# A change to a kernel

A Trainium2 kernel in raw Bass. Each change is traced through the code before it is run; then its result is given, and at the end why.

## The inputs

From the reference program:

~~~python
kernel_name = 'mk_seq_preln_d1_jaxref_r8_c0f7f3'
~~~

The reference program's inputs, by name, type and shape:

~~~text
L0_attn_x: float32 [4, 512, 128]
L0_attn_W_rvk: float32 [384, 128]
L0_attn_W_out: float32 [128, 128]
L0_attn_time_decay: float32 [128]
L0_attn_time_first: float32 [128]
L0_ffn_Wqkv: float32 [6, 128, 3072]
L0_ffn_q_scale: float32 [6, 64]
L0_ffn_k_scale: float32 [6, 64]
L0_ffn_Wo: float32 [6, 1024, 128]
L0_ffn_ln_g: float32 [6, 128]
L0_ffn_ln_b: float32 [6, 128]
L0_ffn_W1: float32 [6, 128, 682]
L0_ffn_b1: float32 [6, 682]
L0_ffn_W2: float32 [6, 341, 128]
L0_ffn_b2: float32 [6, 128]
~~~

## The kernel

This version passes the check below. Parts that the changes do not touch are left out, as marked.

~~~python
from contextlib import ExitStack
import numpy as np
import concourse.bass as bass
from concourse import mybir
F32 = mybir.dt.float32
F32R = mybir.dt.float32r
BF16 = mybir.dt.bfloat16
I32 = mybir.dt.int32
ALU = mybir.AluOpType
ACT = mybir.ActivationFunctionType
AX = mybir.AxisListType
P = 128
BATCH, SEQ = 4, 512
DEPTH, HEADS, DH, WINDOW = 6, 16, 64, 32
INNER = HEADS * DH
NBLK = SEQ // P
NWIN = P // WINDOW
ITEMS = DEPTH * BATCH
BLOCKS = ITEMS * NBLK
# ... lines 20 to 24 left out
PAIRS = HEADS // 2
DIM_INNER = int(P * 4 * 2 / 3)
HID = [P, P, DIM_INNER - 2 * P]
NHID = len(HID)
# ... lines 29 to 32 left out
def shape_constants():
    ident = np.eye(P, dtype=np.float32)
    center = (np.eye(P) - 1.0 / P).astype(np.float32)
    half = np.arange(0, DH, 2, dtype=np.float32)
    inv_freq = (1.0 / np.float32(10000.0) ** (half / np.float32(DH))).astype(np.float32)
    t = np.arange(SEQ, dtype=np.float32)
    freqs = t[:, None] * inv_freq[None, :]
    base = (half + np.float32(0.4 * DH)) / np.float32(1.4 * DH)
    power = (t - SEQ // 2) / np.float32(WINDOW // 2)
# ... lines 42 to 58 left out
    return {"ident": ident, "center": center, "rot": rot,
            "mask": np.ascontiguousarray(mask.astype(np.float32))}
def need(eng, sem, value, most=None):
    value = value if most is None else min(value, most)
    if value > 0:
        eng.wait_ge(sem, value)
# ... lines 65 to 72 left out
class SplitWeights:
    SLOTS = 8
    def __init__(self, sb, sem):
        self.raw = sb("w_raw", [P, 2, CHUNK])
        self.hi, self.lo = sb("w_hi", [P, self.SLOTS, CHUNK], F32R), sb("w_lo", [P, self.SLOTS, CHUNK], F32R)
# ... lines 78 to 82 left out
    def load(self, sp, w_qkv, layer, c):
        need(sp, self.raw_used, W_CHUNKS * layer + c - 1)
        columns = slice(WEIGHT_ORDER[c] * CHUNK, (WEIGHT_ORDER[c] + 1) * CHUNK)
        sp.dma_start(self.raw[:, c % 2, :], w_qkv[layer, :, columns]).then_inc(self.raw_loaded[c % 2], 16)
    def split(self, pool, layer, c):
        n = self.slot(layer, c)
        pool.wait_ge(self.raw_loaded[c % 2], 16 * (W_CHUNKS // 2) * layer + 16 * (c // 2 + 1))
        pool.tensor_scalar(self.hi[:, n, :], self.raw[:, c % 2, :], 1.0, 0.0, ALU.mult, ALU.add).then_inc(self.hi_ready, 1)
        pool.wait_ge(self.hi_ready, W_CHUNKS * layer + c + 1)
        pool.tensor_tensor(self.lo[:, n, :], self.raw[:, c % 2, :], self.hi[:, n, :].bitcast(F32),
                           ALU.subtract).then_inc(self.raw_used, 1)
# ... lines 94 to 98 left out
def load_rows(sp, qk_rows, q_scale, k_scale, layer, loaded):
    h = DH // 2
    for kind, src in ((0, q_scale), (2, k_scale)):
        rows, swap = qk_rows[:, layer % 2, kind, :], qk_rows[:, layer % 2, kind + 1, :]
        for dst, lo, hi in ((rows, 0, DH), (swap[:, 0:h], h, DH), (swap[:, h:DH], 0, h)):
            sp.dma_start(dst, src[layer:layer + 1, lo:hi].to_broadcast([P, hi - lo])).then_inc(loaded, 16)
def build(nc, x, w_rvk, w_out, time_decay, time_first, w_qkv, q_scale, k_scale, w_o, ln_g, ln_b,
          w_1, b_1, w_2, b_2, ident_in, center_in, rot_in, mask_in, out):
    x_res_dram = nc.dram_tensor("x_res_scratch", (P, BATCH, SEQ), F32, kind="Internal").ap()
    with ExitStack() as whole:
        def sb(name, shape, dt=F32, ctx=whole):
            return ctx.enter_context(nc.sbuf_tensor(name, shape, dt))
# ... lines 111 to 113 left out
        wide = whole.enter_context(nc.psum_tensor("wide", [P, 2, 512], F32))
        bank += [wide[:, 0, :], wide[:, 1, :]]
        ident = sb("ident", [P, P])
        center = sb("center", [P, P])
        mean_col = sb("mean_col", [P, 1])
        x_state = sb("x_state", [P, BATCH, SEQ])
# ... lines 120 to 126 left out
        time_mixing(nc, weights, w_qkv, bank, x, w_rvk, w_out, time_decay, time_first, q_scale, k_scale,
                    ln_g, ln_b, b_1, b_2, ident_in, center_in, rot_in, mask_in, ident, center,
                    mean_col, x_state, vecs, qk_rows, rot, mask_bf, ident_bf, x_res_dram)
        transformer(nc, bank, wide, weights, w_qkv, q_scale, k_scale, w_o, w_1, w_2, ident, center, mean_col, x_state, vecs,
                    qk_rows, rot, mask_bf, ident_bf, (B1_UP, B1_GATE, B2, LN_G, LN_B), x_res_dram, out)
def time_mixing(nc, weights, w_qkv, bank, x, w_rvk, w_out, time_decay, time_first, q_scale, k_scale,
                ln_g, ln_b, b_1, b_2, ident_in, center_in, rot_in, mask_in, ident, center,
# ... lines 134 to 136 left out
    with ExitStack() as ctx:
        def sb(name, shape, dt=F32):
            return ctx.enter_context(nc.sbuf_tensor("mix_" + name, shape, dt))
# ... lines 140 to 151 left out
        xn_t, x_t = sb("xn_t", [P, 2, SEQ]), sb("x_t", [P, BATCH, SEQ])
        k_s, v_s, er = sb("k_s", [P, 2, SEQ]), sb("v_s", [P, 2, SEQ]), sb("er", [P, 2, SEQ])
        pp, aa, bb = (sb(name, [P, 2, SEQ + 1]) for name in ("pp", "aa", "bb"))
        xd, yd, e1, e2, f1, f2, rwkv, x_res, xc, xsq = (sb(name, [P, 2, SEQ]) for name in (
            "xd", "yd", "e1", "e2", "f1", "f2", "rwkv", "x_res", "xc", "xsq"))
        e2v, f1a, f2v, f1b, num, den, rden = (sb(name, [P, SEQ]) for name in (
# ... lines 158 to 179 left out
        def _(sp):
# ... lines 181 to 184 left out
            sp.dma_start(ident[:], ident_in).then_inc(loaded_w, 16)
# ... lines 186 to 200 left out
            for part in range(2):
                for j in range(NHID):
                    lo, c = part * DIM_INNER + j * P, part * NHID + j
                    sp.dma_start(vec_rows[DEPTH * c:DEPTH * (c + 1), 0:HID[j]],
                                 b_1[:, lo:lo + HID[j]]).then_inc(loaded_v, 16)
# ... lines 206 to 215 left out
        def _(pool):
            seq = Chain(pool, pool_seq)
            def newton(b):
# ... lines 219 to 222 left out
                for n in range(3):
                    seq(pool.tensor_tensor(s, v_, y, ALU.mult))
                    seq(pool.tensor_tensor(s, s, y, ALU.mult))
                    seq(pool.tensor_scalar(s, s, -0.5, 1.5, ALU.mult, ALU.add))
# ... lines 227 to 238 left out
        def _(dve):
            seq = Chain(dve, dve_seq)
            def root(v_, y, s, w, signal=None):
                seq(dve.tensor_scalar(y.bitcast(I32), v_.bitcast(I32), -0.5, float(0x5F3759DF), ALU.mult, ALU.add))
                seq(dve.tensor_tensor(s, v_, y, ALU.mult))
                seq(dve.tensor_tensor(w, s, y, ALU.mult))
                seq(dve.scalar_tensor_tensor(s, w, -10.0 / 3.0, w, ALU.add, ALU.mult))
                seq(dve.scalar_tensor_tensor(y, s, 5.0, y, ALU.add, ALU.mult))
                seq(dve.tensor_tensor(s, v_, y, ALU.mult))
                seq(dve.scalar_tensor_tensor(w, s, -27.0 / 1024.0, y, ALU.mult, ALU.mult))
                last = dve.scalar_tensor_tensor(y, w, 9.0 / 16.0, y, ALU.add, ALU.mult)
# ... lines 250 to 253 left out
            def statistics(lo, hi):
                for j in range(lo, hi):
                    dve.bn_stats(stats[:, j, :], x_nat[:, j, :]).then_inc(dve_seq, 1)
                seq.count += hi - lo
                dve.wait_ge(dve_seq, seq.count)
                for j in range(lo, hi):
                    dve.bn_aggr(mv[:, j, :], stats[:, j, :]).then_inc(dve_seq, 1)
                seq.count += hi - lo
                dve.wait_ge(dve_seq, seq.count)
                seq(dve.tensor_scalar(var[:, lo:hi], mv[:, lo:hi, 1], EPS, None, ALU.add))
                root(var[:, lo:hi], rstd[:, lo:hi], root_s[:, lo:hi], root_w[:, lo:hi])
            def layer_norm(b):
                if not real(b):
                    return
                for j in range(b * NBLK, (b + 1) * NBLK):
                    dve.tensor_scalar(xn[:, j, :], x_nat[:, j, :], mv[:, j, 0:1],
                                      rstd[:, j:j + 1], ALU.subtract, ALU.mult).then_inc(xn_ready, 1)
            def scan_maximum(b):
# ... lines 272 to 275 left out
                dve.tensor_tensor_scan(pp[:, p, 1:], w_neg[:].to_broadcast([P, SEQ]), k_s[:, p],
                                       NEG_BIG, ALU.add, ALU.max).then_inc(pp_ready, 1)
                dve.wait_ge(pp_ready, b + 1)
                need(dve, e1_ready, b - 1)
                dve.scalar_tensor_tensor(xd[:, p], pp[:, p, 0:SEQ], w_neg[:], k_s[:, p], ALU.add,
                                         ALU.subtract).then_inc(xd_ready, 1)
                need(dve, f1_ready, b - 1)
                dve.scalar_tensor_tensor(yd[:, p], k_s[:, p], first[:], pp[:, p, 0:SEQ], ALU.add,
                                         ALU.subtract).then_inc(yd_ready, 1)
            def scan_state(b):
# ... lines 286 to 290 left out
                dve.tensor_tensor_scan(bb[:, p, 1:], e1[:, p], e2[:, p], 0.0, ALU.mult, ALU.add).then_inc(bb_ready, 1)
                dve.wait_ge(e2v_ready, b + 1)
                dve.tensor_tensor_scan(aa[:, p, 1:], e1[:, p], e2v[:], 0.0, ALU.mult, ALU.add).then_inc(aa_ready, 1)
            def weigh_output(b):
# ... lines 295 to 299 left out
                dve.tensor_tensor(f1b[:], f1[:, p], bb[:, p, 0:SEQ], ALU.mult).then_inc(f1b_ready, 1)
                dve.wait_ge(aa_ready, b + 1)
                dve.tensor_tensor(f1a[:], f1[:, p], aa[:, p, 0:SEQ], ALU.mult).then_inc(f1a_ready, 1)
                dve.wait_ge(f1b_ready, b + 1)
                dve.tensor_tensor(den[:], f1b[:], f2[:, p], ALU.add).then_inc(den_ready, 1)
                dve.wait_ge(f1a_ready, b + 1)
                dve.wait_ge(f2v_ready, b + 1)
                dve.tensor_tensor(num[:], f1a[:], f2v[:], ALU.add).then_inc(num_ready, 1)
                dve.wait_ge(er_ready, b + 1)
                dve.wait_ge(den_ready, b + 1)
                dve.scalar_tensor_tensor(den[:], er[:, p], 1.0, den[:], ALU.add, ALU.mult).then_inc(den2_ready, 1)
# ... lines 311 to 317 left out
            def residual(b):
# ... lines 319 to 325 left out
                dve.tensor_tensor(x_res[:, p], bank[5][:], x_t[:, b], ALU.add).then_inc(res_ready, 1)
            def seed(b):
# ... lines 328 to 332 left out
                seq(dve.tensor_scalar(var2[:, p], bank[7][:, 0:NBLK], EPS, None, ALU.add))
                dve.tensor_scalar(rstd2[:, p].bitcast(I32), var2[:, p].bitcast(I32), -0.5, float(0x5F3759DF),
                                  ALU.mult, ALU.add).then_inc(seeded, 1)
# ... lines 336 to 369 left out
            seq(dve.tensor_scalar(var2[:, p], bank[7][:, 0:NBLK], EPS, None, ALU.add))
# ... lines 371 to 374 left out
        def _(act):
            def take_x(b):
# ... lines 377 to 380 left out
                act.copy(xn_t[:, b % 2], bank[0][:]).then_inc(xt_evac, 1)
                act.wait_ge(xt_ready, 2 * b + 2)
                act.copy(x_t[:, b], bank[1][:]).then_inc(xt_evac, 1)
            def take_k(b):
# ... lines 385 to 388 left out
                act.copy(k_s[:, b % 2], bank[2][:]).then_inc(k_evac, 1)
            def take_vr(b):
# ... lines 391 to 394 left out
                act.copy(v_s[:, b % 2], bank[3][:]).then_inc(v_evac, 1)
# ... lines 396 to 418 left out
            def take_centred(b):
# ... lines 420 to 425 left out
                act.copy(xc[:, p], bank[6][:]).then_inc(cen_evac, 1)
# ... lines 427 to 429 left out
            act.copy(w_rvk_t[:].rearrange("p j c -> p (j c)"), bank[7][:, 0:3 * P]).then_inc(w_t_evac, 1)
# ... lines 431 to 438 left out
            act.copy(w_out_t[:], bank[7][:, 3 * P:4 * P]).then_inc(w_t_evac, 1)
            act.copy(ident_bf[:], ident[:]).then_inc(bf_ready, 1)
            act.wait_ge(loaded_t, 16 * N_TABLE_LOADS)
            act.copy(mask_bf[:].rearrange("p a c -> p (a c)"), mask_f[:].rearrange("p a c -> p (a c)")).then_inc(bf_ready, 1)
# ... lines 443 to 449 left out
            act.copy(vecs[:].rearrange("p c l -> p (c l)"), bank[1][:, 0:N_VEC]).then_inc(v_copied, 1)
# ... lines 451 to 454 left out
        def _(pe):
            def turn_x(b):
# ... lines 457 to 460 left out
                for j in range(NBLK):
                    mm = pe.transpose(bank[0][:, j * P:(j + 1) * P], xn[:, b * NBLK + j, :], ident[:])
# ... lines 463 to 465 left out
                for j in range(NBLK):
                    mm = pe.transpose(bank[1][:, j * P:(j + 1) * P], x_nat[:, b * NBLK + j, :], ident[:])
# ... lines 468 to 494 left out
            def widen(b):
# ... lines 496 to 499 left out
                for j in range(NBLK):
                    mm = pe.transpose(bank[6][:, j * P:(j + 1) * P],
                                      rstd2[:, b % 2, j:j + 1].to_broadcast([P, P]), ident[:])
                mm.then_inc(bc_ready, 1)
            pe.wait_ge(loaded_w, 32)
            for j in range(3):
                mm = pe.transpose(bank[7][:, j * P:(j + 1) * P], w_rvk_nat[:, j, :], ident[:])
            mm.then_inc(w_t_ready, 1)
            turn_x(0)
            pe.wait_ge(w_t_evac, 1)
            project(0)
            turn_x(1)
            project(1)
            pe.wait_ge(loaded_o, 32)
            pe.transpose(bank[7][:, 3 * P:4 * P], w_out_nat[:], ident[:]).then_inc(w_t_ready, 1)
            pe.wait_ge(w_t_evac, 2)
            for b in range(BATCH):
                turn_x(b + 2)
                project(b + 2)
                centre(b - 1)
                output(b)
                widen(b - 1)
            pe.wait_ge(xt_evac, 2 * BATCH)
            pe.wait_ge(loaded_v, 16 * (3 + 2 * NHID))
            pe.transpose(bank[1][:, 0:N_VEC], vec_rows[:], ident[0:N_VEC, 0:N_VEC]).then_inc(v_turned, 1)
            centre(BATCH - 1)
            widen(BATCH - 1)
def transformer(nc, bank, wide, weights, w_qkv, q_scale, k_scale, w_o, w_1, w_2, ident, center, mean_col, x_state, vecs, qk_rows,
                rot, mask_bf, ident_bf, vec_at, x_res_dram, out):
    B1_UP, B1_GATE, B2, LN_G, LN_B = vec_at
    V0, Q0, Q1, K0, K1, V1 = range(6)
    QK_OF = {Q0: 0, Q1: 1, K0: 2, K1: 3}
    TAIL_STEPS = 10
# ... lines 533 to 539 stand in the diff
            return ctx.enter_context(nc.sbuf_tensor(name, shape, dt))
        def sem(name):
# ... lines 542 to 548 stand in the diff
        qk_sin = sb("qk_sin", [P, SINES, CHUNK])
        squares = sb("squares", [P, 2, CHUNK])
        norm2, root_t, root_w = (sb(name, [P, NORMS + NBLK]) for name in ("norm2", "root_t", "root_w"))
        rnorm = sb("rnorm", [P, 2, NORMS + NBLK])
        q_t = sb("q_t", [P, PAIRS, P])
        k_t = sb("k_t", [P, PAIRS, PAD + SEQ])
        v = sb("v", [P, NBLK, 2, HEADS, DH + 1])
        probs = sb("probs", [P, 2, 2, 512])
        row_max = sb("row_max", [P, 2, HPC])
        p_t = sb("p_t", [P, 2, 4, P])
        row_sum = sb("row_sum", [P, 2, 2, 4])
        o = sb("o", [P, 2, 2, 4, DH])
        o_t = sb("o_t", [P, 2, PAIRS, P])
        w_o_s = sb("w_o_s", [P, 2, PAIRS, P])
        w_2_s = sb("w_2_s", [P, NHID, P])
        w_1_hi, w_1_lo = sb("w_1_hi", [P, 2 * NHID, P], F32R), sb("w_1_lo", [P, 2 * NHID, P], F32R)
        xn_hi, xn_lo = sb("xn_hi", [P, SEQ], F32R), sb("xn_lo", [P, SEQ], F32R)
        x1, xs2, hidden = sb("x1", [P, 2, SEQ]), sb("xs2", [P, SEQ]), sb("hidden", [P, NHID, SEQ])
        xc = xn = sb("xc_xn", [P, SEQ])
        xsq = gated = sb("xsq_gated", [P, SEQ])
        x_res, o_nat = weights.raw[:, 0, :], weights.raw[:, 1, :].rearrange("p (j c) -> p j c", c=P)
        x_res_loaded, x1_full, out_turned, out_taken = sem("x_res_loaded"), sem("x1_full"), sem("out_turned"), sem("out_taken")
        out_stored = sem("out_stored")
        w_o_loaded, w_1_loaded, w_2_loaded = sem("w_o_loaded"), sem("w_1_loaded"), sem("w_2_loaded")
        w_1_rounded, w_1_split, rows_loaded, xn_copied = sem("w_1_rounded"), sem("w_1_split"), sem("rows_loaded"), sem("xn_copied")
        v_moved = sems("v_moved", NBLK)
        projected, qk_turned, scored, p_turned = sems("projected", 6), sems("qk_turned", 4), sem("scored"), sems("p_turned", 2)
        weighed, o_turned, wo_done = sems("weighed", 2), sems("o_turned", 2), sem("wo_done")
        centred, var_done, rstd_wide = sem("centred"), sem("var_done"), sem("rstd_wide")
        gate_ready, up_ready, y_ready = sem("gate_ready"), sem("up_ready"), sem("y_ready")
# ... lines 579 to 582 left out
        dve_seq, constants_ready = sem("dve_seq"), sem("constants_ready")
        v_taken, squared, qk_taken = sems("v_taken", 2), sems("squared", 4), sems("qk_taken", 4)
        exp_done, p_taken, o_taken = sems("exp_done", 2), sems("p_taken", 2), sems("o_taken", 2)
        xs_copied, xs2_ready, cen_taken = sem("xs_copied"), sem("xs2_ready"), sem("cen_taken")
        xn_ready, gelu_done = sem("xn_ready"), sem("gelu_done")
        added, normed, xs_ready = sems("added", 4), sems("normed", 4), sem("xs_ready")
        raw_used, tables_ready = weights.raw_used, weights.tables_ready
        def live(g):
            return 0 <= g < BLOCKS
# ... lines 592 to 597 left out
        def batch_slot(item):
            return x_state[:, item % BATCH, :]
        def root_count(g):
            return g + 1 if live(g) else BLOCKS + 1
# ... lines 602 to 605 left out
        def _(sp):
            def move_v(g):
# ... lines 608 to 612 left out
                sp.dma_start(v[PAD:P, t, 0, :, :], v[0:P - PAD, t, 1, :, :]).then_inc(v_moved[t], 16)
                if t > 0:
                    sp.dma_start(v[0:PAD, t, 0, :, :], v[P - PAD:P, t - 1, 1, :, :]).then_inc(v_moved[t], 16)
# ... lines 616 to 638 left out
            load_w_o(0)
            load_w_2(0)
            for step in range(STEPS):
                item, t = divmod(step, NBLK)
                layer = layer_of(item + 1)
                if (item + 1) % BATCH == 0 and layer < DEPTH and t >= NBLK - 2:
                    if t == NBLK - 2:
                        load_w_o(layer)
                    if t == NBLK - 1:
                        weights.load(sp, w_qkv, layer, 4)
                move_v(step)
                if (item + 1) % BATCH == 0 and layer < DEPTH and t == NBLK - 1:
                    weights.load(sp, w_qkv, layer, 5)
                if item % BATCH == 0 and item < ITEMS and t == 2:
                    load_w_1(layer_of(item))
                    if layer_of(item) + 1 < DEPTH:
                        load_rows(sp, qk_rows, q_scale, k_scale, layer_of(item) + 1, rows_loaded)
                if item % BATCH == 2 and layer_of(item) + 1 < DEPTH and t == 0:
                    sp.wait_ge(w_1_split, 4 * (layer_of(item) + 1))
                    for c in range(2):
                        weights.load(sp, w_qkv, layer_of(item) + 1, c)
                if item % BATCH == 3 and layer_of(item) + 1 < DEPTH and t == 1:
                    for c in range(2, 4):
                        weights.load(sp, w_qkv, layer_of(item) + 1, c)
                if t == 2:
                    load_x_res(item - 1)
                    store(item - 2)
                if item % BATCH == 1 and 1 <= layer_of(item) < DEPTH and t == 2:
                    load_w_2(layer_of(item))
            sp.wait_ge(out_stored, 16 * BATCH)
        @block.gpsimd
        def _(pool):
# ... lines 671 to 680 stand in the diff
                pool.wait_ge(rotated[c], g + 1)
                pool.tensor_tensor(qk[:, g % 2, c, :], qk[:, g % 2, c, :], qk_sin[:, (QK_CHUNKS * g + c) % SINES, :], ALU.add).then_inc(added[c], 1)
            def normalise(g, c):
                if not live(g):
                    return
                pool.wait_ge(rooted, g + 1)
                pool.wait_ge(added[c], g + 1)
                view = qk[:, g % 2, c, :].rearrange("p (h d) -> p h d", d=DH)
                pool.tensor_tensor(view, view, rnorm[:, g % 2, c * HPC:(c + 1) * HPC].unsqueeze(2)
                                   .to_broadcast([P, HPC, DH]), ALU.mult).then_inc(normed[c], 1)
            def split_xn(m):
                if not real(m):
                    return
                pool.wait_ge(xn_copied, 2 * (m + 1))
                pool.tensor_tensor(xn_lo[:], xn[:], xn_hi[:].bitcast(F32), ALU.subtract).then_inc(xn_ready, 1)
            def add_first_residual(m):
                if not last(m):
                    return
                b = m % BATCH
                pool.wait_ge(x_res_loaded, 16 * (b + 1))
                pool.wait_ge(xs2_ready, 2 * (m + 1))
                pool.tensor_tensor(x1[:, m % 2, :], x1[:, m % 2, :], x_res, ALU.add).then_inc(x1_full, 1)
            split_tokens(0, 0)
            split_tokens(0, 1)
            for step in range(STEPS):
                item, t = divmod(step, NBLK)
                layer = layer_of(item)
                middle = item % BATCH == 2 and layer + 1 < DEPTH
                ending = item % BATCH == BATCH - 1 and layer + 1 < DEPTH and t == NBLK - 1
                opening = item % BATCH == 0 and 0 < layer < DEPTH and t == 0
                def split_w_1(layer, part):
                    raw = weights.raw[:].rearrange("p a c -> p (a c)")[:, part * DIM_INNER:(part + 1) * DIM_INNER]
                    whole, j = (NHID - 1) * P, part * NHID
                    pieces = ((raw[:, 0:whole].rearrange("p (j c) -> p j c", c=P), slice(j, j + NHID - 1), slice(0, P)),
                              (raw[:, whole:].unsqueeze(1), slice(j + NHID - 1, j + NHID), slice(0, DIM_INNER - whole)))
                    pool.wait_ge(w_1_loaded, 16 * (layer + 1))
                    need(pool, up_ready, NHID * BATCH * layer)
                    for n, (src, tiles, cols) in enumerate(pieces):
                        count = 4 * layer + 2 * part + n + 1
                        pool.tensor_scalar(w_1_hi[:, tiles, cols], src, 1.0, 0.0, ALU.mult, ALU.add).then_inc(w_1_rounded, 1)
                        pool.wait_ge(w_1_rounded, count)
                        pool.tensor_tensor(w_1_lo[:, tiles, cols], src, w_1_hi[:, tiles, cols].bitcast(F32),
                                           ALU.subtract).then_inc(w_1_split, 1)
                def split_weights(layer, c):
                    if c < 2:
                        need(pool, projected[K1 + c], BATCH * NBLK * (layer - 1))
                    else:
                        pool.wait_ge(projected[c - 2], BATCH * NBLK * layer)
                    weights.split(pool, layer, c)
                normalise(step - 1, 3)
                add(step - 1, 2)
                if opening:
                    split_weights(layer, K1)
                normalise(step - 1, 0)
                if item % BATCH == 1 and item < ITEMS and t >= 2:
                    split_w_1(layer, t - 2)
                if ending:
                    split_weights(layer + 1, Q1)
                add(step, 0)
                if opening:
                    split_weights(layer, V1)
                normalise(step - 1, 2)
                if t == 0:
                    split_xn(item - 2)
                add(step, 1)
                if ending:
                    split_weights(layer + 1, K0)
                if t == NBLK - 1:
                    split_tokens(item + 1, 0)
                if t == 0 and item > 0:
                    split_tokens(item, 1)
                normalise(step - 1, 1)
                if t == 0:
                    add_first_residual(item - 2)
                add(step, 3)
                if middle and t == 0:
                    pool.wait_ge(rows_loaded, 16 * 6 * (layer + 1))
                    weights.make_tables(pool, layer + 1, qk_rows, rot)
                if middle and t in (2, 3):
                    split_weights(layer + 1, t - 2)
# ... lines 761 to 768 stand in the diff
            dve.memset(v[:, :, 1, :, DH:DH + 1], 1.0).then_inc(constants_ready, 1)
            dve.wait_ge(constants_ready, N_CONST)
            def rotate(g, c):
                if not live(g):
                    return
                item, t = divmod(g, NBLK)
                layer, kind, src = layer_of(item), 2 * (c // 2), bank_of(Q0 + c)
                if t == 0:
                    dve.wait_ge(tables_ready, 4 * (layer + 1))
                def table(k):
                    return tables[:, layer % 2, k, t, :]
                dve.wait_ge(projected[Q0 + c], g + 1)
                need(dve, qk_turned[c], g - 1)
                dve.tensor_tensor(qk[:, g % 2, c, :].rearrange("p (h d) -> p h d", d=DH),
                                  src[:].rearrange("p (h d) -> p h d", d=DH),
                                  table(kind).unsqueeze(1).to_broadcast([P, HPC, DH]),
                                  ALU.mult).then_inc(dve_seq, 1)
                seq.count += 1
                old = QK_CHUNKS * g + c - SINES
                need(dve, added[old % QK_CHUNKS], old // QK_CHUNKS + 1)
                dve.tensor_tensor(
                    qk_sin[:, (old + SINES) % SINES, :].rearrange("p (h a d) -> p h a d", a=2, d=DH // 2),
                    src[:].rearrange("p (h a d) -> p h a d", a=2, d=DH // 2)[:, :, ::-1, :],
                    table(kind + 1).rearrange("p (a d) -> p a d", a=2).unsqueeze(1)
                    .to_broadcast([P, HPC, 2, DH // 2]), ALU.mult).then_inc(rotated[c], 1)
            def sum_squares(g, c):
                if not live(g):
                    return
                dve.wait_ge(squared[c], g + 1)
                dve.tensor_reduce(norm2[:, c * HPC:(c + 1) * HPC],
                                  squares[:, c % 2, :].rearrange("p (h d) -> p h d", d=DH),
                                  AX.X, ALU.add).then_inc(summed[c], 1)
            def root(g):
# ... lines 802 to 805 left out
                cols = slice(0 if live(g) else NORMS, NORMS + NBLK if with_var else NORMS)
                x, y = norm2[:, cols], rnorm[:, g % 2, cols]
                s, w = root_t[:, cols], root_w[:, cols]
# ... lines 809 to 815 left out
                seq(dve.tensor_scalar(y.bitcast(I32), x.bitcast(I32), -0.5, float(0x5F3759DF), ALU.mult, ALU.add))
                seq(dve.tensor_tensor(s, x, y, ALU.mult))
                seq(dve.tensor_tensor(w, s, y, ALU.mult))
                seq(dve.scalar_tensor_tensor(s, w, -10.0 / 3.0, w, ALU.add, ALU.mult))
                seq(dve.scalar_tensor_tensor(y, s, 5.0, y, ALU.add, ALU.mult))
                seq(dve.tensor_tensor(s, x, y, ALU.mult))
                seq(dve.scalar_tensor_tensor(w, s, -27.0 / 1024.0, y, ALU.mult, ALU.mult))
                dve.scalar_tensor_tensor(y, w, 9.0 / 16.0, y, ALU.add, ALU.mult).then_inc(rooted, 1)
# ... lines 824 to 829 left out
            def shift(g, r):
# ... lines 831 to 834 left out
                dve.tensor_tensor(probs[:, g % 2, r, :].rearrange("p (s k) -> p s k", k=2 * WINDOW),
                                  bank[4 + r][:].rearrange("p (s k) -> p s k", k=2 * WINDOW),
                                  row_max[:, r, :].unsqueeze(2).to_broadcast([P, HPC, 2 * WINDOW]),
                                  ALU.subtract).then_inc(shifted[r], 1)
            def normalise(g, m):
                if not live(g):
                    return
                sums = wide[:, :, 0:4 * (DH + 1)].rearrange("p w (s d) -> p w s d", d=DH + 1)
                dve.wait_ge(weighed[m], 2 * (g + 1))
                dve.reciprocal(row_sum[:, m, :, :].unsqueeze(3), sums[:, :, :, DH:DH + 1]).then_inc(inverted[m], 1)
                dve.wait_ge(inverted[m], g + 1)
                need(dve, o_turned[m], g)
                dve.tensor_tensor(o[:, m, :, :, :], sums[:, :, :, 0:DH],
                                  row_sum[:, m, :, :].unsqueeze(3).to_broadcast([P, 2, 4, DH]),
                                  ALU.mult).then_inc(o_normed[m], 1)
            def residual(g):
# ... lines 851 to 853 left out
                cols = slice(P * t, P * (t + 1))
                dve.wait_ge(wo_done, g + 1)
                dve.tensor_tensor(x1[:, item % 2, cols], bank[4][:, 0:P], batch_slot(item)[:, cols],
                                  ALU.add).then_inc(x1_done, 1)
            def take_var(m):
# ... lines 859 to 861 left out
                dve.tensor_scalar(norm2[:, NORMS:], bank[4][:, 0:NBLK], EPS, None, ALU.add).then_inc(var_taken, 1)
# ... lines 863 to 870 left out
            def gate(m, j):
# ... lines 872 to 877 left out
                dve.scalar_tensor_tensor(hidden[0:n, j, :], bank[4][0:n, :],
                                         vecs[0:n, B1_UP + j, layer_of(m):layer_of(m) + 1],
                                         gated[0:n, :], ALU.add, ALU.mult).then_inc(hidden_ready, 1)
            def finish_item(m):
# ... lines 882 to 887 left out
                dve.scalar_tensor_tensor(batch_slot(m), bank[5][:], vecs[:, B2, layer_of(m):layer_of(m) + 1],
                                         x1[:, m % 2, :], ALU.add, ALU.add).then_inc(x2_done, 1)
# ... lines 890 to 895 left out
                if t == 0:
                    scale_xn(item - 2)
                if t == 1:
                    gate(item - 2, 2)
                normalise(step - 3, 1)
                rotate(step, 1)
                maximum(step - 2, 0)
                maximum(step - 2, 1)
                shift(step - 2, 0)
                sum_squares(step, 0)
                shift(step - 2, 1)
                rotate(step, 2)
                residual(step - 3)
                sum_squares(step, 1)
                rotate(step, 3)
                if t == 0:
                    gate(item - 2, 0)
                if t == 3:
                    take_var(item - 1)
                sum_squares(step, 2)
                if t == 1:
                    finish_item(item - 2)
                sum_squares(step, 3)
                normalise(step - 2, 0)
        @block.scalar
        def _(act):
            half = P // 2
            def shift_tokens(item, part):
                if not real(item):
# ... lines 925 to 938 stand in the diff
                item, t = divmod(g, NBLK)
                c = (V0, V1)[n]
                act.wait_ge(projected[c], g + 1)
                need(act, weighed[1], 2 * (g - NBLK + 1))
                if item > 0 and t + 1 < NBLK:
                    act.wait_ge(v_moved[t + 1], 32 * item)
                act.copy(v[:, t, 1, n * HPC:(n + 1) * HPC, 0:DH],
                         bank_of(c)[:].rearrange("p (h d) -> p h d", d=DH)).then_inc(v_taken[n], 1)
            def square(g, c):
                if not live(g):
                    return
                act.wait_ge(rotated[c], g + 1)
                need(act, summed[(c + 2) % 4], g + 1 if c >= 2 else g)
                act.activation(squares[:, c % 2, :], bank_of(Q0 + c)[:], ACT.Square).then_inc(squared[c], 1)
            def take_qk(g, c):
                if not live(g):
                    return
                t = g % NBLK
                act.wait_ge(qk_turned[c], g + 1)
                need(act, scored, 2 * g)
                pairs = slice(4 * (c % 2), 4 * (c % 2) + 4)
                dst = q_t[:, pairs, :] if c < 2 else k_t[:, pairs, PAD + P * t:PAD + P * (t + 1)]
                act.copy(dst, bank[2 + c % 2][:].rearrange("p (h d) -> p h d", d=P)).then_inc(qk_taken[c], 1)
            def exponentiate(g, r):
                if not live(g):
                    return
                act.wait_ge(shifted[r], g + 1)
                act.activation(probs[:, g % 2, r, :], probs[:, g % 2, r, :], ACT.Exp, scale=QK_SCALE).then_inc(exp_done[r], 1)
            def take_probs(g, r):
# ... lines 968 to 971 left out
                act.copy(p_t[:, r, :, :], bank[2 + r][:].rearrange("p (s q) -> p s q", q=P)).then_inc(p_taken[r], 1)
            def take_o(g, m):
# ... lines 974 to 978 left out
                act.copy(dst[:, :, m, :, :],
                         bank[2 + m][:].rearrange("p (w a q) -> p w a q", w=2, q=WINDOW)).then_inc(o_taken[m], 1)
            def shift_tail(m):
# ... lines 982 to 985 left out
                act.copy(xs2[0:half, :], x1[0:half, m % 2, :]).then_inc(xs2_ready, 1)
                act.copy(xs2[half:P, 1:SEQ], x1[half:P, m % 2, 0:SEQ - 1]).then_inc(xs2_ready, 1)
            def take_centred(m):
# ... lines 989 to 994 left out
                act.copy(xc[:], bank[5][:]).then_inc(cen_taken, 1)
# ... lines 996 to 1013 left out
            def take_out(m):
# ... lines 1015 to 1019 left out
                act.copy(o_nat.rearrange("p j c -> p (j c)"), bank[5][:]).then_inc(out_taken, 1)
            act.wait_ge(constants_ready, N_CONST)
# ... lines 1022 to 1036 left out
                if t == 0:
                    bias_xn(item - 2)
                if t == 3:
                    take_centred(item - 1)
                square(step, 0)
                take_o(step - 3, 0)
                square(step, 1)
                take_o(step - 3, 1)
                exponentiate(step - 2, 0)
                take_qk(step - 1, 3)
                exponentiate(step - 2, 1)
                if t == 0 and item > 0:
                    shift_tokens(item, 1)
                square(step, 2)
                take_probs(step - 2, 0)
                take_probs(step - 2, 1)
                if t == 2:
                    take_out(item - 2)
                if t == 0:
                    gelu(item - 2, 0)
                square(step, 3)
                take_qk(step - 1, 2)
                take_v(step, 1)
        @block.tensor
        def _(pe):
            def project(g, c):
                if not live(g):
                    return
                item, t = divmod(g, NBLK)
# ... lines 1066 to 1072 stand in the diff
                    need(pe, squared[3], g)
                if c == Q0:
                    need(pe, v_taken[1], g)
                if c == Q1:
                    pe.wait_ge(v_taken[0], g + 1)
                if c >= K0:
                    pe.wait_ge(squared[c - 2 - Q0], g + 1)
                l_hi, l_lo = xs_hi[:, P * t:P * (t + 1)], xs_lo[:, P * t:P * (t + 1)]
                n = weights.slot(layer_of(item), c)
                pe.matmul(bank_of(c)[:], l_hi, w_hi[:, n, :], start=True, stop=False)
                pe.matmul(bank_of(c)[:], l_hi, w_lo[:, n, :], start=False, stop=False)
                pe.matmul(bank_of(c)[:], l_lo, w_hi[:, n, :], start=False, stop=True).then_inc(projected[c], 1)
            def turn_qk(g, c, before, value):
                if not live(g):
                    return
                pe.wait_ge(normed[c], g + 1)
                need(pe, before, value)
                for j in range(4):
                    mm = pe.transpose(bank[2 + c % 2][:, j * P:(j + 1) * P],
                                      qk[:, g % 2, c, j * P:(j + 1) * P], ident[:])
                mm.then_inc(qk_turned[c], 1)
            def score(g, step):
                if not live(g):
                    return
                item, t = divmod(step, NBLK)
                for c in range(QK_CHUNKS):
                    pe.wait_ge(qk_taken[c], g + 1)
                need(pe, x1_done, g - 1)
                need(pe, shifted[0], g)
# ... lines 1102 to 1115 left out
                for s in range(2):
                    for place in range(NWIN):
                        w = 2 * (place % 2) + place // 2
                        col = (NWIN * s + place) * 2 * WINDOW
                        for h in range(4):
                            pair = 4 * s + h
                            for r in range(2):
                                row = slice(DH * r, DH * (r + 1))
                                mm = pe.matmul(bank[4 + r][WINDOW * h:WINDOW * (h + 1), col:col + 2 * WINDOW],
                                               q_t[row, pair, WINDOW * w:WINDOW * (w + 1)],
                                               k_t[row, pair, tok + WINDOW * w:tok + WINDOW * w + 2 * WINDOW],
# ... lines 1127 to 1129 left out
            def turn_probs(g, r):
# ... lines 1131 to 1135 left out
                else:
                    need(pe, qk_taken[3], g + 2, BLOCKS)
                    if g + 2 > BLOCKS:
                        need(pe, o_taken[1], g)
                for j in range(4):
                    mm = pe.transpose(bank[2 + r][:, j * P:(j + 1) * P], probs[:, g % 2, r, j * P:(j + 1) * P], ident[:])
                mm.then_inc(p_turned[r], 1)
            def weigh(g, m):
                if not live(g):
                    return
                item, t = divmod(g, NBLK)
                if m == 0:
                    pe.wait_ge(p_taken[0], g + 1)
                    pe.wait_ge(p_taken[1], g + 1)
                    pe.wait_ge(v_moved[t], (16 if t == 0 else 32) * (item + 1))
                    need(pe, o_normed[1], g)
                else:
                    pe.wait_ge(o_normed[0], g + 1)
                for s in range(2):
                    for r in range(2):
                        quad = 2 * s + r
                        for h in range(4):
                            for w in range(2):
                                row = slice(2 * WINDOW * w, 2 * WINDOW * (w + 1))
                                mm = pe.matmul(wide[WINDOW * h:WINDOW * (h + 1), w, quad * (DH + 1):(quad + 1) * (DH + 1)],
                                               p_t[row, r, 2 * s + m, WINDOW * h:WINDOW * (h + 1)],
                                               v[row, t, m, 8 * s + 2 * h + r, :], start=True, stop=True)
                                if quad == 3 and h == 3:
                                    mm.then_inc(weighed[m], 1)
            def turn_o(g, m):
# ... lines 1166 to 1168 left out
                need(pe, qk_taken[m], g + 2, BLOCKS)
                if g + 2 > BLOCKS:
                    pe.wait_ge(p_taken[m], g + 1)
                for w in range(2):
                    for s in range(2):
                        mm = pe.transpose(bank[2 + m][:, (2 * w + s) * P:(2 * w + s + 1) * P],
                                          o[:, m, w, 2 * s:2 * s + 2, :].rearrange("p r d -> p (r d)"), ident[:])
                mm.then_inc(o_turned[m], 1)
            def merge_heads(g):
# ... lines 1178 to 1183 left out
                need(pe, shifted[0], g + 2, BLOCKS)
# ... lines 1185 to 1189 left out
            def centre(m):
# ... lines 1191 to 1193 left out
                need(pe, shifted[1], NBLK * (m + 1) + 1, BLOCKS)
                need(pe, x2_done, m, ITEMS)
                need(pe, out_taken, m - (ITEMS - BATCH), BATCH)
                pe.matmul(bank[5][:], center[:], xs2[:], start=True, stop=True).then_inc(centred, 1)
            def variance(m):
# ... lines 1199 to 1201 left out
                need(pe, x1_done, NBLK * (m + 1) + 1, BLOCKS)
# ... lines 1203 to 1205 left out
            def widen_rstd(m):
# ... lines 1207 to 1210 left out
                for j in range(NBLK):
                    mm = pe.transpose(bank[4][:, j * P:(j + 1) * P],
                                      rnorm[:, g % 2, NORMS + j:NORMS + j + 1].to_broadcast([P, P]), ident[:])
                mm.then_inc(rstd_wide, 1)
            def expand(m, j):
                if not real(m):
                    return
                if j == 0:
                    pe.wait_ge(w_1_split, 4 * (layer_of(m) + 1))
                    pe.wait_ge(xn_ready, m + 1)
                    need(pe, shifted[1], NBLK * (m + 2) - 1, BLOCKS)
                    need(pe, x1_done, NBLK * (m + 2) - 2, BLOCKS)
                else:
                    pe.wait_ge(hidden_ready, NHID * m + j)
                for dst, tile, signal in ((bank[5], NHID + j, gate_ready), (bank[4], j, up_ready)):
                    pe.matmul(dst[:], w_1_hi[:, tile, :], xn_hi[:], start=True, stop=False)
                    pe.matmul(dst[:], w_1_lo[:, tile, :], xn_hi[:], start=False, stop=False)
                    pe.matmul(dst[:], w_1_hi[:, tile, :], xn_lo[:], start=False, stop=True).then_inc(signal, 1)
            def contract(m):
                if not real(m):
                    return
                pe.wait_ge(w_2_loaded, 32 * (layer_of(m) + 1))
                pe.wait_ge(hidden_ready, NHID * (m + 1))
                need(pe, shifted[1], NBLK * (m + 2), BLOCKS)
                for j in range(NHID):
                    n = HID[j]
                    mm = pe.matmul(bank[5][:], w_2_s[0:n, j, :], hidden[0:n, j, :], start=(j == 0), stop=(j == NHID - 1))
                mm.then_inc(y_ready, 1)
            def turn_out(m):
                if not last(m):
                    return
                pe.wait_ge(x2_done, m + 1)
                need(pe, shifted[1], NBLK * (m + 2) + 1, BLOCKS)
                for j in range(NBLK):
                    mm = pe.transpose(bank[5][:, j * P:(j + 1) * P], batch_slot(m)[:, j * P:(j + 1) * P], ident[:])
# ... lines 1246 to 1262 stand in the diff
                project(step, K0)
                project(step, K1)
                turn_qk(step - 1, 3, o_taken[1], step - 2)
                merge_heads(step - 3)
                if t == 1:
                    contract(item - 2)
                turn_probs(step - 2, 0)
                turn_probs(step - 2, 1)
                if t == 0:
                    expand(item - 2, 0)
                if t == 2:
                    turn_out(item - 2)
                if t == 3:
                    variance(item - 1)
                project(step, V1)
                turn_qk(step - 1, 2, p_taken[0], step - 1)
                weigh(step - 2, 0)
                turn_qk(step - 1, 1, p_taken[1], step - 1)
                if t == 0:
                    expand(item - 2, 1)
_INS = ["L0_attn_x", "L0_attn_W_rvk", "L0_attn_W_out", "L0_attn_time_decay", "L0_attn_time_first",
        "L0_ffn_Wqkv", "L0_ffn_q_scale", "L0_ffn_k_scale", "L0_ffn_Wo", "L0_ffn_ln_g", "L0_ffn_ln_b",
        "L0_ffn_W1", "L0_ffn_b1", "L0_ffn_W2", "L0_ffn_b2"]
def kernel(**inputs):
    import numpy as _np
    import concourse.bacc as _bacc
    from concourse import mybir as _mybir
    from concourse.bass_utils import run_bass_kernel_spmd as _run
    nc = _bacc.Bacc("TRN2", target_bir_lowering=False, num_devices=1)
# ... lines 1292 to 1298 left out
    args.append(nc.dram_tensor("out_0", (BATCH, SEQ, P), F32, kind="ExternalOutput").ap())
# ... lines 1300 to 1302 left out
~~~

## The check

Each version is built for the chip and then run in the instruction-level simulator with its race detector on. The run must end, and the outputs must be finite and agree with the reference within bounds. A version can fail by a data race, a semaphore race, a deadlock, NaN or inf, wrong values, a read of memory that it has not written, or a refusal by the build. The simulator fills memory that was never written with NaN and refuses most reads of bytes that still belong to an earlier tile.

## Change 1, to the kernel above

~~~diff
--- before.py
+++ after.py
@@ -533,7 +533,7 @@
     STEPS = BLOCKS + TAIL_STEPS
     PAD = WINDOW
     NORMS = QK_CHUNKS * HPC
-    N_CONST = 9
+    N_CONST = 10
     SINES = 3
     with ExitStack() as ctx:
         def sb(name, shape, dt=F32):
@@ -542,7 +542,6 @@
             return ctx.enter_context(nc.semaphore(name))
         def sems(name, n):
             return [sem(f"{name}{i}") for i in range(n)]
-        xs = sb("xs", [P, SEQ])
         xs_hi, xs_lo = sb("xs_hi", [P, SEQ], F32R), sb("xs_lo", [P, SEQ], F32R)
         w_hi, w_lo, tables = weights.hi, weights.lo, weights.tables
         qk = sb("qk", [P, 2, QK_CHUNKS, CHUNK])
@@ -671,10 +670,15 @@
             def split_tokens(item, part):
                 if not real(item):
                     return
-                cols = slice(part * SEQ // 2, (part + 1) * SEQ // 2)
-                pool.wait_ge(xs_copied, 3 * (2 * item + part + 1))
-                pool.tensor_tensor(xs_lo[:, cols], xs[:, cols],
-                                   xs_hi[:, cols].bitcast(F32), ALU.subtract).then_inc(xs_ready, 1)
+                xb, half = batch_slot(item), P // 2
+                lo, hi = part * SEQ // 2, (part + 1) * SEQ // 2
+                lo1 = max(lo, 1)
+                pool.wait_ge(xs_copied, 2 * (2 * item + part + 1))
+                pool.tensor_tensor(xs_lo[0:half, lo:hi], xb[0:half, lo:hi],
+                                   xs_hi[0:half, lo:hi].bitcast(F32), ALU.subtract).then_inc(xs_ready, 1)
+                pool.tensor_tensor(xs_lo[half:P, lo1:hi], xb[half:P, lo1 - 1:hi - 1],
+                                   xs_hi[half:P, lo1:hi].bitcast(F32), ALU.subtract).then_inc(xs_ready, 1)
+                pool.wait_ge(xs_ready, 2 * (2 * item + part + 1))
             def add(g, c):
                 if not live(g):
                     return
@@ -761,8 +765,10 @@
         @block.vector
         def _(dve):
             seq = Chain(dve, dve_seq)
-            for z in (xs[:, 0:1], k_t[:, :, 0:PAD], xs2[:, 0:1], v[0:PAD, 0, 0, :, :]):
+            for z in (k_t[:, :, 0:PAD], xs2[:, 0:1], v[0:PAD, 0, 0, :, :]):
                 dve.memset(z, 0.0).then_inc(constants_ready, 1)
+            for z in (xs_hi, xs_lo):
+                dve.tensor_scalar(z[:, 0:1], ident[:, 0:1], 0.0, 0.0, ALU.mult, ALU.add).then_inc(constants_ready, 1)
             for z in (w_1_hi, w_1_lo):
                 for j in (NHID - 1, 2 * NHID - 1):
                     dve.tensor_scalar(z[:, j, HID[-1]:P], ident[:, HID[-1]:P], 0.0, 0.0, ALU.mult, ALU.add).then_inc(constants_ready, 1)
@@ -925,14 +931,12 @@
                     return
                 xb = batch_slot(item)
                 lo, hi = part * SEQ // 2, (part + 1) * SEQ // 2
-                before, lo1 = 3 * (2 * item + part), max(lo, 1)
+                lo1 = max(lo, 1)
                 need(act, x2_done, item - BATCH + 1)
-                need(act, xs_ready, 2 * (item - 1) + part + 1)
-                act.copy(xs[0:half, lo:hi], xb[0:half, lo:hi]).then_inc(xs_copied, 1)
-                act.copy(xs[half:P, lo1:hi], xb[half:P, lo1 - 1:hi - 1]).then_inc(xs_copied, 1)
-                act.wait_ge(xs_copied, before + 2)
+                need(act, xs_ready, 2 * (2 * (item - 1) + part + 1))
                 need(act, projected[V1], NBLK * (item - 1) + 2 * part + 2)
-                act.copy(xs_hi[:, lo:hi], xs[:, lo:hi]).then_inc(xs_copied, 1)
+                act.copy(xs_hi[0:half, lo:hi], xb[0:half, lo:hi]).then_inc(xs_copied, 1)
+                act.copy(xs_hi[half:P, lo1:hi], xb[half:P, lo1 - 1:hi - 1]).then_inc(xs_copied, 1)
             def take_v(g, n):
                 if not live(g):
                     return
@@ -1066,7 +1070,7 @@
                 if t == 0:
                     pe.wait_ge(raw_used, W_CHUNKS * layer_of(item) + c + 1)
                 if t % 2 == 0 and c == 0:
-                    pe.wait_ge(xs_ready, 2 * item + t // 2 + 1)
+                    pe.wait_ge(xs_ready, 2 * (2 * item + t // 2 + 1))
                     if g == 0:
                         pe.wait_ge(constants_ready, N_CONST)
                 if c == V0:
@@ -1246,17 +1250,17 @@
                 mm.then_inc(out_turned, 1)
             for step in range(STEPS):
                 item, t = divmod(step, NBLK)
+                turn_qk(step - 2, 0, qk_taken[2], step - 1)
                 project(step, V0)
                 project(step, Q0)
-                turn_qk(step - 2, 0, qk_taken[2], step - 1)
                 if t == 1:
                     expand(item - 2, 2)
                 if t == 3:
                     centre(item - 1)
+                weigh(step - 3, 1)
                 project(step, Q1)
                 if t == 0:
                     widen_rstd(item - 2)
-                weigh(step - 3, 1)
                 turn_o(step - 3, 0)
                 score(step - 2, step)
                 turn_o(step - 3, 1)
~~~

### Trace

1. The diff, hunk by hunk.
- `N_CONST` goes from 9 to 10 (`constants_ready`).
- The SBUF tensor `xs` is removed.
- Pool `split_tokens` reads `batch_slot(item)` in two partition halves. It waits on `xs_copied` in steps of 2, increments `xs_ready` twice and ends on an `xs_ready` wait.
- The DVE memset of `xs[:, 0:1]` goes; two `tensor_scalar` writes zero column 0 of `xs_hi` and `xs_lo`.
- ACT `shift_tokens` copies `x_state` straight into `xs_hi`. The third copy and its `xs_copied` wait go.
- PE `project` waits on a doubled `xs_ready` count.
- PE order: `turn_qk(step - 2, 0, ...)` (bank 2) moves to the front of the step; `weigh(step - 3, 1)` (`wide`) moves before `project(step, Q1)`.

2. Constants. Before: 4 memsets + 4 `w_1` writes + 1 memset of ones = 9. After: 3 + 2 + 4 + 1 = 10, equal to `N_CONST`. The new writes use the operand form of the `w_1_hi` lines beside them: F32 `ident` in, F32R out, one SBUF input, both from partition 0. `ident` is loaded in `time_mixing`. ACT overwrites `xs_hi[0:64, 0]` only after `act.wait_ge(constants_ready, N_CONST)`. Pool overwrites `xs_lo[0:64, 0]` after `xs_copied >= 2`, which ACT raises after that wait. PE waits for 10 at g = 0. Column 0 is defined before its first read.

3. Counts. Each `shift_tokens` adds 2 to `xs_copied`; each `split_tokens` adds 2 to `xs_ready`.
- Item 0, part 0: Pool waits for 2 and leaves `xs_ready` at 2; PE at t = 0 waits 2·(0+0+1) = 2.
- Item 0, part 1: Pool waits for 4; PE at t = 2 waits 4.
- Item 5, part 1: Pool waits 24; ACT needs `xs_ready >= 2·(8+2)` = 20, the end of item 4, part 1.
- Item 23, part 1: 96 on both, the totals.
Every wait is even, so it covers both halves. The trailing Pool wait asks for the same even counts.

4. Shapes and values. Part 0: lo = 0, hi = 256, lo1 = 1. The lower half reads `xb[64:128, 0:255]` and `xs_hi[64:128, 1:256]` and writes `xs_lo[64:128, 1:256]`, 255 columns each. Part 1: `xb[64:128, 255:511]` against columns 256:512. ACT uses the same ranges, so lo = shifted x − hi, and `[64:128, 0]` stays zero in both. All three operands start on the same partition. GpSimd touches SBUF only. The two Pool writes cover disjoint partitions and read nothing the other wrote.

5. The new Pool read of `x_state`. Is it after the producing write? ACT waits `need(act, x2_done, item - BATCH + 1)`, then raises `xs_copied`, which Pool waits on. Is it before the next overwrite, `finish_item(item)` at step 4·(item+2)+1? That instruction reads `bank[5]` from `contract(item)`. PE issues `contract` long after `project` waited on `xs_ready` for both parts of that item. The waits of `finish_item` are left out (lines 882 to 887); `y_ready` is the only signal `contract` gives, so the chain runs through it.

6. Overwrite of `xs_hi` and `xs_lo`. ACT still waits `projected[V1] >= NBLK·(item−1) + 2·part + 2`: 2 for item 1, part 0, meaning V1 of blocks 0 and 1, the last readers of columns 0:256. The Trainium skill, "TensorE: Matmul & The Clock Gate", states that matmuls start and end in program order, so earlier projections are done too. Pool's earlier read of `xs_hi` is covered by the `xs_ready` wait. The removed `act.wait_ge(xs_copied, before + 2)` guarded only `xs`.

7. Trailing Pool wait. It waits only on Pool's own two instructions, so it cannot join a cycle.

8. `turn_qk(s−2, 0)` at the front of step s: can it deadlock? It needs `normed[0] >= s−1`, from Pool `normalise(step − 1, 0)` at step s−1. That needs `rooted >= s−1`, `added[0]`, and the earlier `add(s−2, 2)`, all from projections of step s−2 or DVE's start of step s−1. It also needs `qk_taken[2] >= s−1`, from `take_qk(step − 1, 2)` near the end of ACT step s−1, fed by PE's `turn_qk` of step s−1. Nothing of step s is required. At an `opening` step, `split_weights(layer, K1)` waits on `projected[K0]` of the previous step.

9. Bank 2 under that move. The previous PE writer is `turn_qk(s−2, 2)`, and the wait on `qk_taken[2]` covers its reader. In the tail, g = 95 at step 97 waits 96, reached at step 96. The move crosses only V0 and Q0. `bank_of` is not printed, but `turn_probs` and `turn_qk` write banks 2 and 3 while projections are still being squared, so projections sit elsewhere. The two projections keep their own waits. A wait moved earlier still precedes every later instruction. What is lost is that `turn_qk` follows the waits of V0 and Q0 (`xs_ready`, `raw_used`, `squared[3]`, `v_taken[1]`); none concerns bank 2 or `qk`.

10. `weigh(s−3, 1)` before Q1: deadlock? It waits `o_normed[0] >= s−2`, from `normalise(step − 2, 0)`, the last DVE call of step s−1. That needs `weighed[0]` from PE step s−1 and `o_turned[0] >= s−3`, also from step s−1. It crosses only Q1 and `widen_rstd`. No cycle forms.

11. Does `weigh` lose an order it had through Q1's `pe.wait_ge(v_taken[0], g + 1)` or `widen_rstd`'s waits? It reads `v[row, t, 1]` of block s−3. `weigh(s−3, 0)` at step s−1 follows `project(s−1, Q1)`, which waited `v_taken[0] >= s`. `project(s, Q0)` waited `v_taken[1] >= s`. Both cover block s−3. `p_t` is covered by the `p_taken` waits in the m = 0 call, and `wide` by `o_normed[0]`. In the tail the same waits were met at step 95.

12. Do readers of `weighed[1]` suffer? It rises earlier in the queue. `take_v(s)` needs `weighed[1] >= 2·(s−3)`, from step s−1. DVE `normalise(s−3, 1)` waits 2·(s−2) and precedes `rotate(step, 1)`, the order PE now follows. Does anything rely on `weighed[1]` implying Q1 is done? `rotate` waits on `projected` itself. The waits of `take_probs` are left out (968 to 971); `weigh` precedes `turn_probs` in both orders.

13. Forecast. Counts, ranges and zeroing agree, SBUF shrinks by 2 KiB per partition, and the two PE moves need only work from the previous step. The riskiest new access is Pool's read of `x_state`. It is closed on the read side by `pool.wait_ge(xs_copied, ...)` behind ACT's `x2_done` wait. On the overwrite side it is closed by PE's `xs_ready` wait ahead of `contract`. The version is expected to pass.

Verdict before the run: it passes the check (chance of passing: 82 in 100).

### Result

The version failed with a data race.

~~~text
RaceCondition: Serialization hazard (Pool instruction with Q7 core 4 reading SBUF partitions 64-79 then Pool instruction with Q7 core 0 reading SBUF partitions 64-79): the earlier instruction is Pool instruction #86 and engine Pool is only synchronized with Pool instructions through #82 when the current instruction issues; two Q7 cores both reading, or both writing, the same 16 SBUF partitions at the same time can corrupt data and hang the Pool engine (seen on trn2 hardware). Make the Pool engine wait for the earlier instruction's completion before it issues the current one.
Earlier instruction:
I-1401 :  PL TensorTensor wait:S[rotated1]>=4 out=[dt.float32@qk_set+2560:[[4096, 128], [1, 512]]] in=[dt.float32@qk_set+2560:[[4096, 128], [1, 512]], dt.float32@qk_sin_set+512:[[1536, 128], [1, 512]]] op=AluOpType.add  update:S[added1]++1
Current instruction:
I-1404 :  PL TensorTensor out=[dt.float32r@xs_lo_set+32769:[[512, 64], [1, 255]]] in=[dt.float32@x_state_set+131584:[[2048, 64], [1, 255]], dt.float32@xs_hi_set+32769:[[512, 64], [1, 255]]] op=AluOpType.subtract  update:S[xs_ready]++1
~~~

## Trying a fix

The message pairs I-1401, Pool instruction #86, with I-1404. I-1401 is `add(3, 1)` over 128 partitions, so its core 4 reads 64-79. I-1404 is the second subtraction of `split_tokens(1, 0)`; its operands start at partition 64, so core 0 reads 64-79. At step 3 these calls follow each other, and Pool is synchronized only through #82. `xs_copied` says nothing about the add, and the trailing `xs_ready` wait comes after both subtractions. The added line that starts at `xs_lo[half:P, lo1:hi]` set the fault off. One repair is to make Pool wait for all its earlier work before that line. Waiting for the first subtraction, `4 * item + 2 * part + 1`, does so at every call site, whichever Pool instruction came before; `added[1]` would not fit the call after `split_weights(layer + 1, K0)`.

~~~diff
--- before.py
+++ after.py
@@ -677,4 +677,5 @@
                 pool.tensor_tensor(xs_lo[0:half, lo:hi], xb[0:half, lo:hi],
                                    xs_hi[0:half, lo:hi].bitcast(F32), ALU.subtract).then_inc(xs_ready, 1)
+                pool.wait_ge(xs_ready, 2 * (2 * item + part) + 1)
                 pool.tensor_tensor(xs_lo[half:P, lo1:hi], xb[half:P, lo1 - 1:hi - 1],
                                    xs_hi[half:P, lo1:hi].bitcast(F32), ALU.subtract).then_inc(xs_ready, 1)
~~~

The first subtraction starts at partition 0, so its cores match those of the full-width add. Its completion needs all eight cores, hence the add is finished too. For item 1, part 0 the wait is for 5, after 4 earlier increments. The trailing wait for 6 protects later full-width instructions. The new wait needs only Pool's own preceding work, so no cycle arises. The remaining risk is a second fault in the moved `turn_qk` or `weigh`, or in left-out waits. Chance of passing: 84 in 100.

The patched version passed the check.

The run confirms that the one added wait clears the reported pair and that no second fault shows in the check; the patched version was not run on a chip. The patch cures the fault: Pool now waits for a real completion at each call of `split_tokens`. It gives up the overlap of the two subtractions on Pool and keeps the whole change. The printed code shows no other place to mend.

## Why change 1 failed

The deciding rule comes from the message: two Q7 cores must not both read, or both write, the same 16 partitions unsynchronized, whatever the tensors. Before the change, `xs_lo[:, cols]` spanned 128 partitions, which kept each core on its own partitions without any wait between consecutive Pool instructions. The message reports corruption and hangs on trn2.

The trace in hindsight. Step 4 closed with "The two Pool writes cover disjoint partitions and read nothing the other wrote." That compared the two new instructions with each other, by bytes, and left open which Q7 cores run a slice that starts at partition 64. No step asked which earlier Pool instructions could still be running when the second subtraction issues; step 8 named some Pool calls, but only to look for a deadlock.

The added trailing `pool.wait_ge(xs_ready, ...)` was a Pool-on-Pool wait after the pair with no counterpart before the second subtraction. Steps 3 and 7 checked it only for counts and cycles. Step 13 therefore ranked the wrong risk: the access was the right one, but the danger lay on Pool's own queue.

The counts in steps 2, 3, 6 and 12 recount correctly. Step 8 misnamed a wait: `split_weights(layer, K1)` waits on `projected[c - 2]` with c = 4, which is `projected[Q1]`, not `projected[K0]`; it is still work of the previous step, so the deadlock argument holds. Step 11's tail claim falls short for block 95: at step 95 `project` waits only `v_taken[1] >= 95`. The order holds all the same, because `weigh(95, 0)` waits `p_taken[0] >= 96`, which ACT raises at step 97, after `take_v(95, 1)` in its queue.

To carry over. When a change makes two GpSimd compute instructions start at different partitions, and both read or both write some of the same partitions, find which Q7 core serves those partitions in each. If the cores differ, check that a completion wait on Pool orders the earlier instruction before the later one, even where they share no tensor and other Pool instructions stand between them.
